# A change to a kernel

A Trainium2 kernel in Tile for eight cores. Each change is traced through the code before it is run; then its result is given, and at the end why.

## The inputs

From the reference program:

~~~python
kernel_name = 'mk_xattn_ffn_d1_seqx_r4_e438a9'
~~~

The reference program's inputs, by name, type and shape, before any split over the cores:

~~~text
x: bfloat16 [8, 512, 256]
ctx_1024: bfloat16 [8, 512, 256]
L0_xattn_Wq: bfloat16 [256, 256]
L0_xattn_bq: bfloat16 [256]
L0_xattn_Wk: bfloat16 [256, 256]
L0_xattn_bk: bfloat16 [256]
L0_xattn_Wv: bfloat16 [256, 256]
L0_xattn_bv: bfloat16 [256]
L0_xattn_gamma: bfloat16 [256]
L0_xattn_beta: bfloat16 [256]
L0_ffn_gate_w: bfloat16 [8, 256]
L0_ffn_expert_w: bfloat16 [8, 256, 256]
~~~

## The kernel

This version passes the check below.

~~~python
from concourse import bass, mybir
BF = mybir.dt.bfloat16
F32 = mybir.dt.float32
I32 = mybir.dt.int32
U32 = mybir.dt.uint32
ALU = mybir.AluOpType
AF = mybir.ActivationFunctionType
ET = mybir.EngineType
def input_shard_spec():
    sp = (("core_a", "core_b", "hbm"), None, None)
    return {"x": sp, "ctx_1024": sp}
def kernel(tc, ins, outs):
    nc = tc.nc
    with (
        tc.sbuf_pool(name="const", bufs=1) as cp,
        tc.sbuf_pool(name="work", bufs=2) as wp,
        tc.sbuf_pool(name="ptile", bufs=8) as pp,
        tc.psum_pool(name="psum", bufs=1) as sp,
        tc.manual_schedule(),
    ):
        _body(tc, nc, ins, outs[0], cp, wp, pp, sp)
def _body(tc, nc, ins, out, cp, wp, pp, sp):
    x, ctx = ins["x"], ins["ctx_1024"]
    x_sb = cp.tile([128, 4, 256], BF, name="x_sb")
    ctxT = cp.tile([128, 2, 512], BF, name="ctxT")
    wk = cp.tile([128, 2, 256], BF, name="wk")
    wq = cp.tile([128, 2, 256], BF, name="wq")
    wvT = cp.tile([128, 2, 256], BF, name="wvT")
    weT = cp.tile([128, 2, 2048], BF, name="weT")
    rows = cp.tile([1, 2, 16, 2, 16], BF, name="rows")
    bvb = cp.tile([128, 256], BF, name="bvb")
    wkD = cp.tile([128, 2, 16, 2, 16], BF, name="wkD")
    wqD = cp.tile([128, 2, 16, 2, 16], BF, name="wqD")
    gb = cp.tile([128, 2, 256], BF, name="gb")
    gw = cp.tile([8, 256], BF, name="gw")
    xr = x[0].rearrange("(c p) f -> p c f", p=128)
    nc.sync.dma_start(out=x_sb[:, 0, :], in_=xr[:, 0, :])
    nc.scalar.dma_start(out=wk[:], in_=ins["L0_xattn_Wk"][:, :].rearrange("(b p) i -> p b i", p=128))
    nc.sync.dma_start_transpose(out=ctxT[:], in_=ctx[0])
    nc.scalar.dma_start(out=wq[:], in_=ins["L0_xattn_Wq"][:, :].rearrange("(b p) i -> p b i", p=128))
    nc.scalar.dma_start(out=x_sb[:, 1, :], in_=xr[:, 1, :])
    nc.sync.dma_start_transpose(out=wvT[:], in_=ins["L0_xattn_Wv"][:, :])
    nc.sync.dma_start_transpose(out=weT[:], in_=ins["L0_ffn_expert_w"][:, :, :].rearrange("e f h -> (e f) h"))
    one1 = cp.tile([128, 128], BF, name="one1")
    onesm = cp.tile([128, 512], BF, name="onesm")
    ident = cp.tile([128, 128], BF, name="ident")
    negI = cp.tile([128, 128], BF, name="negI")
    iota8 = cp.tile([128, 8], F32, name="iota8")
    iotai = cp.tile([128, 8], I32, name="iotai")
    V = cp.tile([128, 4, 16, 32], BF, name="V")
    xb = cp.tile([128, 4, 256], BF, name="xb")
    st1 = cp.tile([128, 4, 6], F32, name="st1")
    mv1 = cp.tile([128, 4, 2], F32, name="mv1")
    rs1 = cp.tile([128, 4], F32, name="rs1")
    xn = cp.tile([128, 4, 256], BF, name="xn")
    KT = cp.tile([128, 4, 512], BF, name="KT")
    QT = cp.tile([128, 4, 512], BF, name="QT")
    xnT = cp.tile([128, 2, 512], BF, name="xnT")
    biasc = cp.tile([128, 8], F32, name="biasc")
    gT = cp.tile([128, 2, 8], BF, name="gT")
    warm = cp.tile([1, 1], F32, name="warm")
    mhalf = cp.tile([128, 4], F32, name="mhalf")
    chk = cp.tile([128, 4], F32, name="chk")
    okc = cp.tile([128, 4], F32, name="okc")
    o3 = cp.tile([128, 258], BF, name="o3")
    ev3 = cp.tile([128, 8, 258], BF, name="ev3")
    okm = cp.tile([128, 1], BF, name="okm")
    flag = cp.tile([1, 1], I32, name="flag")
    nc.vector.memset(one1[:], 1.0)
    nc.vector.memset(onesm[:], 1.0)
    nc.vector.memset(mhalf[:], -0.5)
    nc.scalar.activation(out=warm[:], in_=one1[0:1, 0:1], func=AF.Exp)
    nc.gpsimd.dma_start(out=rows[:, 0], in_=ins["L0_xattn_bk"][:].rearrange("(h d) -> h d", d=16).unsqueeze(1).to_broadcast([16, 2, 16]).unsqueeze(0))
    nc.gpsimd.dma_start(out=rows[:, 1], in_=ins["L0_xattn_bq"][:].rearrange("(h d) -> h d", d=16).unsqueeze(1).to_broadcast([16, 2, 16]).unsqueeze(0))
    nc.gpsimd.affine_select(out=ident[:], in_=one1[:], compare_op=ALU.is_equal, fill=0.0, base=0, pattern=[[-1, 128]], channel_multiplier=1)
    nc.gpsimd.dma_start(out=x_sb[:, 2:4, :], in_=xr[:, 2:4, :])
    nc.gpsimd.dma_start(out=bvb[:], in_=ins["L0_xattn_bv"][:].unsqueeze(0).to_broadcast([128, 256]))
    nc.vector.memset(V[:].rearrange("p a b c -> p (a b c)").bitcast(U32), 0)
    def rstd(dst, var):
        nc.vector.tensor_scalar_add(dst, var, 1e-5)
        nc.gpsimd.tensor_tensor(out=dst, in0=dst, in1=mhalf[:, 0 : dst.shape[1]], op=ALU.pow)
    def ln1a(cs):
        for c in cs:
            nc.vector.bn_stats(st1[:, c, :], x_sb[:, c, :])
        for c in cs:
            nc.vector.bn_aggr(mv1[:, c, :], st1[:, c, :])
        lo, hi = cs[0], cs[-1] + 1
        rstd(rs1[:, lo:hi], mv1[:, lo:hi, 1])
    def ln1b(c):
        nc.vector.tensor_scalar(out=xn[:, c, :], in0=x_sb[:, c, :], scalar1=mv1[:, c, 0:1], scalar2=rs1[:, c : c + 1], op0=ALU.subtract, op1=ALU.mult)
    def wdup(ps, dst, src, h0, h1, eng):
        n = (h1 - h0) * 32
        b0 = h0 // 8
        for kb in range(2):
            nc.tensor.matmul(
                ps[:, kb * n : (kb + 1) * n],
                lhsT=src[:, b0, kb * 128 : (kb + 1) * 128],
                rhs=ident[:, 16 * (h0 - 8 * b0) : 16 * (h1 - 8 * b0)].rearrange("p (h d) -> p h d", d=16).unsqueeze(2).to_broadcast([128, h1 - h0, 2, 16]),
                start=True, stop=True, skip_group_check=True,
            )
        if eng is None:
            return
        sv = ps[:, 0 : 2 * n].rearrange("p (k m) -> p k m", k=2)
        dv = dst[:, :, h0:h1].rearrange("p k h j d -> p k (h j d)")
        if eng == "act":
            nc.scalar.activation(out=dv, in_=sv, func=AF.Copy)
        else:
            nc.vector.tensor_copy(dv, sv)
    def bank(i, shape=(128, 512), dt=F32):
        return sp.tile(list(shape), dt, name="b%d" % i, offset=2048 * i)
    def wdev(ps, dst, c):
        nc.vector.tensor_copy(dst[:, :, 4 * c : 4 * c + 4].rearrange("p k h j d -> p k (h j d)"), ps[:, 0:256].rearrange("p (k m) -> p k m", k=2))
    def dup(ap, c):
        return ap[:, 4 * c : 4 * c + 4].rearrange("p h j d -> p (h j d)")
    def dummy(k, n=512, ps=None):
        ps = ps or bank(6)
        for _ in range(k):
            nc.tensor.matmul(ps[:, 0:n], lhsT=onesm[:, 0:128], rhs=onesm[:, 0:n], start=True, stop=True, skip_group_check=True)
    def biases(bps):
        for i in range(2):
            for c in range(4):
                j = 4 * i + c
                nc.tensor.matmul(bps[:, j : j + 1], lhsT=dup(rows[:, i], c), rhs=onesm[0:1, 0:1], start=True, stop=True, skip_group_check=True)
        nc.vector.tensor_copy(biasc[:], bps[:, 0:8])
    def xtr(b, cs):
        n = len(cs) * 128
        ps = bank(b, [128, 2, 256], BF)
        for i, c in enumerate(cs):
            for kb in range(2):
                nc.tensor.transpose(ps[:, kb, i * 128 : (i + 1) * 128], xn[:, c, kb * 128 : (kb + 1) * 128], ident[:])
        nc.vector.tensor_copy(xnT[:, :, cs[0] * 128 : (cs[-1] + 1) * 128], ps[:, :, 0:n])
    pairs = [(0, (0, 1, 2, 3), qq) for qq in range(4)]
    pairs += [(c, (2 * kp, 2 * kp + 1), qh) for c in range(1, 4) for qh in range(2) for kp in range(2)]
    NP = len(pairs)
    def qk(t, S, hls):
        c, kcs, qq = t
        w = 512 // len(kcs)
        for kk, kc in enumerate(kcs):
            for hl in hls:
                o = (hl % 2) * 512 + kk * w
                dst = S[hl // 2][:, o : o + w]
                src = QT[32 * hl : 32 * hl + 32, c, :]
                if c:
                    dst = dst.rearrange("p (q r) -> p q r", r=32)
                    src = src.rearrange("p (r q) -> p q r", q=16)[:, 8 * qq : 8 * qq + 8, :]
                else:
                    src = src[:, qq * 128 : (qq + 1) * 128]
                nc.tensor.matmul(dst, lhsT=KT[32 * hl : 32 * hl + 32, c, kc * 128 : (kc + 1) * 128], rhs=src, start=True, stop=True, skip_group_check=True, tile_position=(32 * hl, 0))
    ring = [0]
    def stile(j=None):
        if j is None:
            j = ring[0] = (ring[0] + 1) % 3
        return sp.tile([128, 1024], F32, name="S%d" % j, offset=4096 * j)
    def ex(S):
        P = pp.tile([128, 1024], BF, name="P")
        nc.scalar.activation(out=P[:], in_=S[:], func=AF.Exp, scale=0.5, bias=-24.0)
        return P
    def pv(acc, P, t):
        c, kcs, qq = t
        w = 512 // len(kcs)
        for kk, kc in enumerate(kcs):
            for hl in range(4):
                o = (hl % 2) * 512 + kk * w
                nc.tensor.matmul(acc[32 * hl : 32 * hl + 32, qq * w : (qq + 1) * w], lhsT=V[:, kc, 4 * c + hl, :], rhs=P[hl // 2][:, o : o + w], start=kc == 0, stop=kc == 3, tile_position=(0, 32 * hl), skip_group_check=True)
    def state(c):
        d = dict(
            zt=wp.tile([128, 16, 32], F32, name="zt"),
            rec=wp.tile([128, 16], F32, name="rec"),
            y=wp.tile([128, 256], BF, name="y"),
            s1=wp.tile([128, 12], F32, name="s1"),
            m1=wp.tile([128, 2], F32, name="m1"),
            r1=wp.tile([128, 1], F32, name="r1"),
            t=wp.tile([128, 256], F32, name="t"),
            x2=wp.tile([128, 256], BF, name="x2"),
            s2=wp.tile([128, 6], F32, name="s2"),
            m2=wp.tile([128, 2], F32, name="m2"),
            r2=wp.tile([128, 1], F32, name="r2"),
            sc=wp.tile([128, 8], F32, name="sc"),
            mx=wp.tile([128, 8], F32, name="mx"),
            ix=wp.tile([128, 8], U32, name="ix"),
            oh=wp.tile([128, 8], F32 if c >= 2 else BF, name="ohl" if c >= 2 else "oh"),
            xT=wp.tile([128, 2, 128], BF, name="xT"),
            o=wp.tile([128, 256], BF, name="o"),
            sm=wp.tile([128, 1], BF, name="sm"),
            nt=wp.tile([128, 256], BF, name="nt"),
            h=wp.tile([128, 256], BF, name="h"),
            xs=wp.tile([128, 256], F32, name="xs"),
            gj=wp.tile([128, 16], F32, name="gj"),
        )
        return d
    def z1(c, d, acc, h):
        zt, rec = d["zt"], d["rec"]
        q = slice(8 * h, 8 * h + 8)
        if c == 0:
            if h == 0:
                nc.vector.transpose(zt[:], acc[:].rearrange("p (r q) -> p q r", q=16))
        else:
            nc.vector.transpose(zt[:, q, :], acc[:, 256 * h : 256 * h + 256].rearrange("p (q r) -> p q r", r=32))
        nc.vector.reciprocal(rec[:, q], zt[:, q, 16])
    def z2(c, d, h, eng):
        zt, rec, y = d["zt"], d["rec"], d["y"]
        q = slice(8 * h, 8 * h + 8)
        f = slice(128 * h, 128 * h + 128)
        eng.tensor_tensor(out=zt[:, q, 0:16], in0=zt[:, q, 0:16], in1=rec[:, q].unsqueeze(2).to_broadcast([128, 8, 16]), op=ALU.mult)
        eng.tensor_tensor(out=y[:, f].rearrange("p (q d) -> p q d", d=16), in0=zt[:, q, 0:16], in1=xn[:, c, f].rearrange("p (q d) -> p q d", d=16), op=ALU.add)
    def z3(d, h):
        nc.vector.bn_stats(d["s1"][:, 6 * h : 6 * h + 6], d["y"][:, 128 * h : 128 * h + 128])
    def stat1(d):
        nc.vector.bn_aggr(d["m1"][:], d["s1"][:])
        rstd(d["r1"][:], d["m1"][:, 1:2])
    def guard(c, d):
        nc.vector.scalar_tensor_tensor(out=d["gj"][:], in0=d["zt"][:, :, 16], scalar=d["m1"][:, 1:2], in1=d["rec"][:], op0=ALU.add, op1=ALU.add, accum_out=chk[:, c : c + 1])
    def guard_row():
        nc.vector.tensor_scalar(out=okc[:], in0=chk[:], scalar1=1e30, scalar2=None, op0=ALU.is_le)
        with nc.allow_low_precision(reason="0 or 1"):
            nc.vector.tensor_reduce(out=o3[:, 256:258], in_=okc[:].unsqueeze(1).to_broadcast([128, 2, 4]), axis=mybir.AxisListType.X, op=ALU.min)
    def x2_pool(c, d):
        nc.vector.tensor_scalar(out=d["nt"][:], in0=d["y"][:], scalar1=d["m1"][:, 0:1], scalar2=d["r1"][:], op0=ALU.subtract, op1=ALU.mult)
        nc.gpsimd.tensor_tensor(out=d["t"][:], in0=d["nt"][:], in1=gb[:, 0, :], op=ALU.mult)
        nc.gpsimd.tensor_tensor(out=d["x2"][:], in0=d["t"][:], in1=xb[:, c, :], op=ALU.add)
    def x2_t(d):
        nc.vector.scalar_tensor_tensor(out=d["t"][:], in0=d["y"][:], scalar=d["m1"][:, 0:1], in1=gb[:, 0, :], op0=ALU.subtract, op1=ALU.mult)
    def x2_dve(c, d, acc_sum):
        with nc.allow_low_precision(reason="row sum feeds a bf16 matmul operand"):
            nc.vector.scalar_tensor_tensor(out=d["x2"][:], in0=d["t"][:], scalar=d["r1"][:], in1=xb[:, c, :], op0=ALU.mult, op1=ALU.add, accum_out=d["sm"][:] if acc_sum else None)
    def stat2(d):
        nc.vector.bn_stats(d["s2"][:], d["x2"][:])
        nc.vector.bn_aggr(d["m2"][:], d["s2"][:])
        rstd(d["r2"][:], d["m2"][:, 1:2])
    def hnorm(d):
        nc.vector.tensor_scalar(out=d["h"][:], in0=d["x2"][:], scalar1=d["m2"][:, 0:1], scalar2=d["r2"][:], op0=ALU.subtract, op1=ALU.mult)
        nc.gpsimd.tensor_tensor(out=d["xs"][:], in0=d["x2"][:], in1=d["h"][:], op=ALU.add)
    def htr(d):
        tp = bank(7, [128, 2, 128], BF)
        for kb in range(2):
            nc.tensor.transpose(tp[:, kb, :], d["h"][:, kb * 128 : (kb + 1) * 128], ident[:])
        nc.vector.tensor_copy(d["xT"][:], tp[:])
    def gate(d, gps):
        for kb in range(2):
            nc.tensor.matmul(gps, lhsT=d["xT"][:, kb, :], rhs=gT[:, kb, :], start=kb == 0, stop=kb == 1, skip_group_check=True)
        nc.vector.tensor_copy(d["sc"][:], gps)
        nc.vector.max(d["mx"][:], d["sc"][:])
        nc.vector.max_index(d["ix"][:], d["mx"][:], d["sc"][:])
        nc.vector.tensor_scalar(out=d["oh"][:], in0=iota8[:], scalar1=d["ix"][:, 0:1], scalar2=None, op0=ALU.is_equal)
    def ohb_mm(d, n):
        m = bank(7)
        for i in range(4):
            e = 4 * n + i
            nc.tensor.matmul(m[:, i * 128 : (i + 1) * 128], lhsT=d["oh"][:, e : e + 1].to_broadcast([128, 128]), rhs=ident[:], start=True, stop=True, skip_group_check=True)
        d["ohb"] = m
        if n == 0:
            d["xm"] = wp.tile([128, 2, 8, 128], BF, name="xm")
    def ohb_tt(d, n):
        for kb in range(2):
            nc.vector.tensor_tensor(
                out=d["xm"][:, kb, 4 * n : 4 * n + 4, :],
                in0=d["ohb"][:].rearrange("p (e q) -> p e q", e=4),
                in1=d["xT"][:, kb, :].unsqueeze(1).to_broadcast([128, 4, 128]),
                op=ALU.mult,
            )
    def experts_m(d, es):
        if 0 in es:
            d["sel"] = bank(7)[:, 0:256]
        for e in es:
            for kb in range(2):
                nc.tensor.matmul(d["sel"], lhsT=d["xm"][:, kb, e, :], rhs=weT[:, kb, e * 256 : (e + 1) * 256], start=e == 0 and kb == 0, stop=e == 7 and kb == 1, skip_group_check=True)
    def out_h(d):
        nc.vector.tensor_tensor(out=d["o"][:], in0=d["sel"], in1=d["xs"][:], op=ALU.add)
    def exp_mm(d, n, e_):
        for kb in range(2):
            nc.tensor.matmul(e_, lhsT=d["xT"][:, kb, :], rhs=weT[:, kb, n * 512 : (n + 1) * 512], start=kb == 0, stop=kb == 1, skip_group_check=True)
    def exp_sel(d, n, e_, eng):
        tmp = d["tmp%d" % n] = wp.tile([128, 2, 256], BF, name="tmp%d" % n)
        if eng == "act":
            for i in range(2):
                e = 2 * n + i
                nc.scalar.activation(out=tmp[:, i, :], in_=e_[:, i * 256 : (i + 1) * 256], func=AF.Copy, scale=d["oh"][:, e : e + 1])
        else:
            nc.vector.tensor_tensor(out=tmp[:], in0=e_.rearrange("p (e f) -> p e f", e=2), in1=d["oh"][:, 2 * n : 2 * n + 2].unsqueeze(2).to_broadcast([128, 2, 256]), op=ALU.mult)
    def exp_acc(d, n, sel, start, stop):
        for i in range(2):
            nc.tensor.matmul(sel, lhsT=ident[:], rhs=d["tmp%d" % n][:, i, :], start=start and i == 0, stop=stop and i == 1, skip_group_check=True)
    def send(c, d):
        every = wp.tile([128, 8, 256], BF, name="every")
        with tc.collective(replica_groups=[list(range(8))], shared_outs=[every[:]], sems=1) as cc:
            (recv,) = cc.sems
            cc.remote_dma_broadcast_einops(every[:], d["o"][:], remote_sem=recv, repeat="R p f -> S p R f")
            cc.wait_inc(recv, 16, acquire=[every[:]])
        nc.sync.dma_start(out=out[:, c * 128 : (c + 1) * 128, :].rearrange("r p f -> p r f"), in_=every[:])
    def wd(ps, dst, src, c, eng="dve"):
        wdup(ps, dst, src, 4 * c, 4 * c + 4, eng)
    def mbank():
        return bank(7)
    def kmm(i, c, ps, o=0, n=512):
        w, src = ((wkD, ctxT), (wqD, xnT))[i]
        for kb in range(2):
            nc.tensor.matmul(ps[:, 0:n], lhsT=dup(w[:, kb], c), rhs=src[:, kb, o : o + n], start=kb == 0, stop=kb == 1, skip_group_check=True)
    def kev(i, c, ps, o=0, n=512, eng="dve"):
        dst = (KT, QT)[i][:, c, o : o + n]
        bias = biasc[:, 4 * i + c : 4 * i + c + 1]
        if eng == "act":
            nc.scalar.activation(out=dst, in_=ps[:, 0:n], func=AF.Identity, bias=bias, scale=1.0)
        else:
            nc.vector.tensor_scalar(out=dst, in0=ps[:, 0:n], scalar1=bias, scalar2=None, op0=ALU.add)
    def vmm(kc, ps):
        for kb in range(2):
            nc.tensor.matmul(ps, lhsT=ctxT[:, kb, kc * 128 : (kc + 1) * 128], rhs=wvT[:, kb, :], start=kb == 0, stop=kb == 1, skip_group_check=True)
    def vev(kc, ps):
        nc.vector.tensor_tensor(out=V[:, kc, :, 0:16], in0=ps.rearrange("p (h d) -> p h d", h=16), in1=bvb[:].rearrange("p (h d) -> p h d", h=16), op=ALU.add)
    dummy(4)
    ln1a([0])
    wps = bank(4)
    wd(wps, wkD, wk, 0, "act")
    dummy(2)
    ln1b(0)
    biases(bank(7))
    nc.vector.bn_stats(st1[:, 1, :], x_sb[:, 1, :])
    xtr(3, [0])
    wps = bank(5)
    wd(wps, wqD, wq, 0, "act")
    b0, b1, b2 = bank(0), bank(1), bank(2)
    kmm(0, 0, b0, 0, 256)
    kev(0, 0, b0, 0, 256, "act")
    nc.vector.bn_stats(st1[:, 2, :], x_sb[:, 2, :])
    nc.vector.bn_aggr(mv1[:, 1, :], st1[:, 1, :])
    rstd(rs1[:, 1:2], mv1[:, 1:2, 1])
    kmm(0, 0, b1, 256, 256)
    kmm(1, 0, b2, 0, 128)
    kev(1, 0, b2, 0, 128)
    kev(0, 0, b1, 256, 256, "act")
    ln1b(1)
    S = [stile(0), stile(1)]
    qk(pairs[0], S, (0, 1))
    qk(pairs[0], S, (2, 3))
    nc.gpsimd.dma_start(out=gb[:, 0, :], in_=ins["L0_xattn_gamma"][:].unsqueeze(0).to_broadcast([128, 256]))
    nc.vector.bn_stats(st1[:, 3, :], x_sb[:, 3, :])
    for c in (2, 3):
        nc.vector.bn_aggr(mv1[:, c, :], st1[:, c, :])
    xtr(4, [1])
    rstd(rs1[:, 2:4], mv1[:, 2:4, 1])
    b5 = bank(5)
    dummy(2, 512, b5)
    kmm(1, 0, b5, 128, 128)
    kev(1, 0, b5, 128, 128)
    nc.gpsimd.dma_start(out=gb[:, 1, :], in_=ins["L0_xattn_beta"][:].unsqueeze(0).to_broadcast([128, 256]))
    dummy(2, 512)
    ln1b(2)
    ln1b(3)
    nc.gpsimd.dma_start(out=gw[:], in_=ins["L0_ffn_gate_w"][:, :])
    nc.gpsimd.iota(iotai[:], [[1, 8]], base=0, channel_multiplier=0)
    T = {}
    D = {}
    accs = {}
    Ps = {}
    def do_pv(k):
        c = pairs[k][0]
        if c not in accs:
            accs[c] = bank(6)
        pv(accs[c], Ps[k], pairs[k])
    def slot(n):
        if n == 0:
            T["wk"] = bank(7)
            wd(T["wk"], wkD, wk, 1, None)
            T["wq"] = bank(4)
            wd(T["wq"], wqD, wq, 1, None)
        elif n == 1:
            xtr(6, [2, 3])
            wdev(T["wk"], wkD, 1)
            T["m"] = bank(5)
            kmm(1, 0, T["m"], 256, 256)
            kev(1, 0, T["m"], 256, 256)
        elif n == 2:
            wdev(T["wq"], wqD, 1)
            T["k"] = bank(6)
            kmm(0, 1, T["k"])
        elif n == 3:
            kev(0, 1, T["k"])
            T["q"] = bank(7)
            kmm(1, 1, T["q"])
        elif n == 4:
            kev(1, 1, T["q"])
            T["v0"] = bank(4)
            vmm(0, T["v0"][:, 0:256])
            vmm(1, T["v0"][:, 256:512])
        elif n == 5:
            vev(0, T["v0"][:, 0:256])
            vev(1, T["v0"][:, 256:512])
            T["v1"] = bank(7)
            vmm(2, T["v1"][:, 0:256])
            vmm(3, T["v1"][:, 256:512])
            nc.vector.memset(V[:, :, :, 16:17], 1.0)
        elif n == 6:
            vev(2, T["v1"][:, 0:256])
            vev(3, T["v1"][:, 256:512])
            for c in range(4):
                nc.gpsimd.tensor_tensor(out=xb[:, c, :], in0=x_sb[:, c, :], in1=gb[:, 1, :], op=ALU.add)
        elif n == 7:
            do_pv(0)
            T["m"] = bank(7)
            wd(T["m"], wkD, wk, 2)
            nc.vector.tensor_copy(iota8[:], iotai[:])
            nc.vector.tensor_scalar(out=negI[:], in0=ident[:], scalar1=-1.0 / 256.0, scalar2=None, op0=ALU.mult)
        elif n == 8:
            do_pv(1)
            do_pv(2)
            T["m"] = bank(7)
            wd(T["m"], wqD, wq, 2)
        elif n == 9:
            do_pv(3)
            T["m"] = bank(7)
            kmm(0, 2, T["m"])
            kev(0, 2, T["m"])
        elif n == 10:
            d = D[0] = state(0)
            z1(0, d, accs[0], 0)
            z1(0, d, accs[0], 1)
            z2(0, d, 0, nc.gpsimd)
            z2(0, d, 1, nc.gpsimd)
            T["m"] = bank(7)
            kmm(1, 2, T["m"])
            kev(1, 2, T["m"])
        elif n == 11:
            do_pv(4)
            T["m"] = bank(7)
            wd(T["m"], wkD, wk, 3)
        elif n == 12:
            do_pv(5)
            z3(D[0], 0)
            z3(D[0], 1)
            stat1(D[0])
            T["m"] = bank(7)
            wd(T["m"], wqD, wq, 3)
        elif n == 13:
            D[1] = state(1)
            z1(1, D[1], accs[1], 0)
            T["m"] = bank(7)
            kmm(0, 3, T["m"])
            x2_pool(0, D[0])
            z2(1, D[1], 0, nc.gpsimd)
            kev(0, 3, T["m"])
        elif n == 14:
            do_pv(6)
            T["m"] = bank(7)
            kmm(1, 3, T["m"])
            kev(1, 3, T["m"])
        elif n == 15:
            stat2(D[0])
            z3(D[1], 0)
            gps = bank(7)
            for b in range(2):
                nc.tensor.matmul(gps[:, b * 8 : b * 8 + 8], lhsT=gw[:, b * 128 : (b + 1) * 128], rhs=ident[0:8, 0:8], start=True, stop=True, skip_group_check=True)
            nc.vector.tensor_copy(gT[:], gps[:, 0:16].rearrange("p (b e) -> p b e", b=2))
        elif n == 16:
            do_pv(7)
            hnorm(D[0])
            z1(1, D[1], accs[1], 1)
            z2(1, D[1], 1, nc.gpsimd)
        elif n == 17:
            htr(D[0])
        elif n == 18:
            do_pv(8)
            gate(D[0], bank(7)[:, 0:8])
            z3(D[1], 1)
            stat1(D[1])
        elif n == 19:
            guard(0, D[0])
            ohb_mm(D[0], 0)
            ohb_tt(D[0], 0)
            x2_pool(1, D[1])
        elif n == 20:
            do_pv(9)
            D[2] = state(2)
            z1(2, D[2], accs[2], 0)
            z2(2, D[2], 0, nc.gpsimd)
        elif n == 21:
            ohb_mm(D[0], 1)
            ohb_tt(D[0], 1)
            stat2(D[1])
        elif n == 22:
            do_pv(10)
            z3(D[2], 0)
            hnorm(D[1])
            experts_m(D[0], range(0, 3))
        elif n == 23:
            experts_m(D[0], range(3, 8))
        elif n == 24:
            do_pv(11)
            out_h(D[0])
            send(0, D[0])
            z1(2, D[2], accs[2], 1)
            htr(D[1])
            z2(2, D[2], 1, nc.vector)
            z3(D[2], 1)
            stat1(D[2])
        elif n == 25:
            gate(D[1], bank(7)[:, 0:8])
            guard(1, D[1])
            guard(2, D[2])
            x2_t(D[2])
            x2_dve(2, D[2], False)
        elif n == 26:
            do_pv(12)
            ohb_mm(D[1], 0)
            ohb_tt(D[1], 0)
        elif n == 27:
            stat2(D[2])
            ohb_mm(D[1], 1)
            ohb_tt(D[1], 1)
        elif n == 28:
            do_pv(13)
            D[3] = state(3)
            z1(3, D[3], accs[3], 0)
            z2(3, D[3], 0, nc.gpsimd)
            hnorm(D[2])
            experts_m(D[1], range(0, 3))
        elif n == 29:
            experts_m(D[1], range(3, 8))
        elif n == 30:
            do_pv(14)
            out_h(D[1])
            send(1, D[1])
            htr(D[2])
            z3(D[3], 0)
        elif n == 31:
            gate(D[2], bank(7)[:, 0:8])
    for k in range(NP):
        nS = None
        early_ = k < 3
        P0 = ex(S[0])
        if k + 1 < NP:
            if early_:
                nS = [stile(0), stile(1)]
            else:
                if k == 3:
                    ring[0] = 1
                nS = [stile(), stile()]
            qk(pairs[k + 1], nS, (0, 1) if early_ else (0, 1, 2, 3))
        slot(2 * k)
        P1 = ex(S[1])
        if early_:
            qk(pairs[k + 1], nS, (2, 3))
        Ps[k] = (P0, P1)
        S = nS
        slot(2 * k + 1)
    d2, d3 = D[2], D[3]
    do_pv(15)
    z1(3, d3, accs[3], 1)
    z2(3, d3, 1, nc.vector)
    z3(d3, 1)
    stat1(d3)
    x2_t(d3)
    b2 = [bank(2), bank(3), bank(4), bank(5)]
    sel2 = bank(2 + 4 - 6)
    for n in range(4):
        exp_mm(d2, n, b2[n][:])
        exp_sel(d2, n, b2[n][:], "act")
    x2_dve(3, d3, True)
    guard(3, d3)
    guard_row()
    for n in range(4):
        exp_acc(d2, n, sel2[:, 0:256], n == 0, n == 3)
    m = mbank()
    for kb in range(2):
        sl = m[:, kb * 128 : (kb + 1) * 128]
        nc.tensor.matmul(sl, lhsT=d3["x2"][:, kb * 128 : (kb + 1) * 128], rhs=ident[:], start=True, stop=False, skip_group_check=True)
        nc.tensor.matmul(sl, lhsT=d3["sm"][:].to_broadcast([128, 128]), rhs=negI[:], start=False, stop=True, skip_group_check=True)
    nc.vector.tensor_copy(d3["xT"][:], m[:, 0:256].rearrange("p (k q) -> p k q", k=2))
    d2["sel"] = sel2[:, 0:256]
    out_h(d2)
    b3 = [bank(2), bank(3), bank(4), bank(5)]
    gate(d3, mbank()[:, 0:8])
    stat2(d3)
    send(2, d2)
    sel = bank(1)[:, 0:256]
    nc.tensor.matmul(sel, lhsT=ident[:], rhs=d3["x2"][:], start=True, stop=False, skip_group_check=True)
    for n in range(4):
        exp_mm(d3, n, b3[n][:])
        exp_sel(d3, n, b3[n][:], ("dve", "act")[n % 2])
    for n in range(4):
        exp_acc(d3, n, sel, False, n == 3)
    mr = wp.tile([128, 1], F32, name="mr")
    xq = wp.tile([128, 256], BF, name="xq")
    nc.vector.tensor_tensor(out=mr[:], in0=d3["m2"][:, 0:1], in1=d3["r2"][:], op=ALU.mult)
    nc.vector.tensor_scalar(out=xq[:], in0=d3["x2"][:], scalar1=mr[:], scalar2=None, op0=ALU.subtract)
    nc.vector.scalar_tensor_tensor(out=o3[:, 0:256], in0=sel, scalar=d3["r2"][:], in1=xq[:], op0=ALU.mult, op1=ALU.add)
    with tc.collective(replica_groups=[list(range(8))], shared_outs=[ev3[:]], sems=1) as cc:
        (recv,) = cc.sems
        cc.remote_dma_broadcast_einops(ev3[:], o3[:], remote_sem=recv, repeat="R p f -> S p R f")
        cc.wait_inc(recv, 16, acquire=[ev3[:]])
    nc.sync.dma_start(out=out[:, 384:512, :].rearrange("r p f -> p r f"), in_=ev3[:, :, 0:256])
    with nc.allow_low_precision(reason="0 or 1"):
        nc.vector.tensor_reduce(out=okm[:], in_=ev3[:, :, 256], axis=mybir.AxisListType.X, op=ALU.min)
    fps = bank(7)[0:1, 0:1]
    nc.tensor.matmul(fps, lhsT=okm[:], rhs=onesm[:, 0:1], start=True, stop=True, skip_group_check=True)
    nc.vector.tensor_scalar(out=flag[:], in0=fps, scalar1=127.5, scalar2=None, op0=ALU.is_lt)
    fv = nc.values_load(flag[:], min_val=0, max_val=1)
    QTf = QT[:].rearrange("p c q -> p (c q)")
    KTf = KT[:].rearrange("p c q -> p (c q)")
    xnf = xn[:].rearrange("p c f -> p (c f)")
    xbf = xb[:].rearrange("p c f -> p (c f)")
    def exact_chunk(c, V2, oall):
        Qc = wp.tile([128, 512], BF, name="e_q")
        Kc = wp.tile([128, 512], BF, name="e_k")
        Vc = wp.tile([128, 4, 128], BF, name="e_v")
        nc.gpsimd.tensor_copy(Qc[:], QTf[:, bass.ds(c * 512, 512)])
        nc.gpsimd.tensor_copy(Kc[:], KTf[:, bass.ds(c * 512, 512)])
        nc.gpsimd.tensor_copy(Vc[:], V2[:].rearrange("p k h d -> p k (h d)")[:, :, bass.ds(c * 128, 128)])
        acc = bank(6)
        for hl in range(4):
            g = slice(32 * hl, 32 * hl + 32)
            for qt in range(4):
                S = bank(qt % 2)
                nc.tensor.matmul(S[:], lhsT=Qc[g, qt * 128 : (qt + 1) * 128], rhs=Kc[g, :], start=True, stop=True, skip_group_check=True, tile_position=(32 * hl, 0))
                s_ok = wp.tile([128, 512], F32, name="e_ok")
                okn = wp.tile([128, 512], I32, name="e_okn")
                mxr = wp.tile([128, 1], F32, name="e_mx")
                P = wp.tile([128, 512], BF, name="e_p")
                PT = wp.tile([128, 4, 128], BF, name="e_pt")
                nc.gpsimd.memset(s_ok[:], float("-inf"))
                s_sb = wp.tile([128, 512], F32, name="e_s")
                nc.scalar.activation(out=s_sb[:], in_=S[:], func=AF.Copy)
                nc.vector.tensor_tensor(out=okn[:], in0=s_sb[:], in1=s_sb[:], op=ALU.is_equal)
                nc.vector.copy_predicated(s_ok[:], okn[:], s_sb[:])
                nc.vector.tensor_reduce(out=mxr[:], in_=s_ok[:], axis=mybir.AxisListType.X, op=ALU.max)
                nc.gpsimd.tensor_scalar(out=mxr[:], in0=mxr[:], scalar1=-0.5, scalar2=None, op0=ALU.mult)
                nc.scalar.activation(out=P[:], in_=s_ok[:], func=AF.Exp, bias=mxr[:], scale=0.5)
                tp = bank(2 + qt % 2, [128, 4, 128], BF)
                for kc in range(4):
                    nc.tensor.transpose(tp[:, kc, :], P[:, kc * 128 : (kc + 1) * 128], ident[:])
                nc.vector.tensor_copy(PT[:], tp[:])
                for kc in range(4):
                    nc.tensor.matmul(acc[g, qt * 128 : (qt + 1) * 128], lhsT=Vc[:, kc, g], rhs=PT[:, kc, :], start=kc == 0, stop=kc == 3, tile_position=(0, 32 * hl), skip_group_check=True)
        d = state(3)
        zt, rec, y = d["zt"], d["rec"], d["y"]
        za = wp.tile([128, 16, 16], F32, name="e_za")
        zb = wp.tile([128, 16, 16], F32, name="e_zb")
        zok = wp.tile([128, 16, 16], I32, name="e_zok")
        nc.vector.transpose(zt[:], acc[:].rearrange("p (r q) -> p q r", q=16))
        nc.vector.reciprocal(rec[:], zt[:, :, 16])
        nc.vector.tensor_tensor(out=za[:], in0=zt[:, :, 0:16], in1=rec[:].unsqueeze(2).to_broadcast([128, 16, 16]), op=ALU.mult)
        nc.vector.tensor_tensor(out=zok[:], in0=za[:], in1=za[:], op=ALU.is_equal)
        nc.gpsimd.memset(zb[:], 0.0)
        nc.vector.copy_predicated(zb[:], zok[:], za[:])
        nc.vector.tensor_tensor(out=y[:], in0=zb[:].rearrange("p q d -> p (q d)"), in1=xnf[:, bass.ds(c * 256, 256)], op=ALU.add)
        z3(d, 0)
        z3(d, 1)
        stat1(d)
        x2_t(d)
        nc.vector.scalar_tensor_tensor(out=d["x2"][:], in0=d["t"][:], scalar=d["r1"][:], in1=xbf[:, bass.ds(c * 256, 256)], op0=ALU.mult, op1=ALU.add)
        stat2(d)
        hnorm(d)
        htr(d)
        gate(d, bank(7)[:, 0:8])
        d["oh"] = wp.tile([128, 8], BF, name="oh")
        nc.vector.tensor_scalar(out=d["oh"][:], in0=iota8[:], scalar1=d["ix"][:, 0:1], scalar2=None, op0=ALU.is_equal)
        for n in range(2):
            ohb_mm(d, n)
            ohb_tt(d, n)
        experts_m(d, range(8))
        nc.vector.tensor_tensor(out=oall[:, bass.ds(c * 256, 256)], in0=d["sel"], in1=d["xs"][:], op=ALU.add)
    with tc.If(fv != 0, preferred_fallthrough_block=False):
        V2 = cp.tile([128, 4, 16, 32], BF, name="V2")
        vok = cp.tile([128, 4, 16, 32], mybir.dt.int16, name="vok")
        oall = cp.tile([128, 1024], BF, name="oall")
        eall = cp.tile([128, 8, 1024], BF, name="eall")
        nc.vector.tensor_tensor(out=vok[:], in0=V[:], in1=V[:], op=ALU.is_equal)
        nc.vector.memset(V2[:].rearrange("p a b c -> p (a b c)").bitcast(U32), 0)
        nc.vector.copy_predicated(V2[:], vok[:], V[:])
        with tc.For_i(0, 4, 1) as c:
            exact_chunk(c, V2, oall)
        with tc.collective(replica_groups=[list(range(8))], shared_outs=[eall[:]], sems=1) as cc:
            (recv,) = cc.sems
            cc.remote_dma_broadcast_einops(eall[:], oall[:], remote_sem=recv, repeat="R p f -> S p R f")
            cc.wait_inc(recv, 16, acquire=[eall[:]])
        for c in range(4):
            nc.sync.dma_start(out=out[:, c * 128 : (c + 1) * 128, :].rearrange("r p f -> p r f"), in_=eall[:, :, c * 256 : (c + 1) * 256])
~~~

## The check

Each version is built for the chip and then run in the instruction-level simulator with its race detector on. The run must end, and the outputs must be finite and agree with the reference within bounds. A version can fail by a data race, a semaphore race, a deadlock, NaN or inf, wrong values, a read of memory that it has not written, or a refusal by the build. The simulator fills memory that was never written with NaN and refuses most reads of bytes that still belong to an earlier tile. Tile gives a tile its slot at its first write; tiles of one tag take their slots in the order in which the code first writes them, while other ready work may be reordered; a deadlock over slots is found when the kernel is built. The race detector takes semaphore waits and drains, with what follows from them, as order. Queue order serves between TensorE's matmuls and transposes, except in the row-tile case below; on another engine it does not order a compute instruction's write after an earlier compute instruction's read, whatever the distance. It also counts as data races, when nothing orders them, two engines on one PSUM bank and 32-partition quadrant, reads included; two matmuls from different row tiles of one tiling mode into one bank and quadrant; and two Pool instructions in which different Q7 cores both read or both write the same 16 partitions, the cores being counted from each operand's start partition. A wait on an engine's compute instruction covers its earlier compute instructions. Most reads of SBUF or PSUM bytes last written under another tensor's name are refused, padding included.

## Change 1, to the kernel above

~~~diff
--- before.py
+++ after.py
@@ -63,7 +63,8 @@
     chk = cp.tile([128, 4], F32, name="chk")
     okc = cp.tile([128, 4], F32, name="okc")
     o3 = cp.tile([128, 258], BF, name="o3")
-    ev3 = cp.tile([128, 8, 258], BF, name="ev3")
+    everys = [cp.tile([128, 8, 258 if c == 3 else 256], BF, name="ev%d" % c) for c in range(4)]
+    ev3 = everys[3]
     okm = cp.tile([128, 1], BF, name="okm")
     flag = cp.tile([1, 1], I32, name="flag")
     nc.vector.memset(one1[:], 1.0)
@@ -164,28 +165,28 @@
                 nc.tensor.matmul(acc[32 * hl : 32 * hl + 32, qq * w : (qq + 1) * w], lhsT=V[:, kc, 4 * c + hl, :], rhs=P[hl // 2][:, o : o + w], start=kc == 0, stop=kc == 3, tile_position=(0, 32 * hl), skip_group_check=True)
     def state(c):
         d = dict(
-            zt=wp.tile([128, 16, 32], F32, name="zt"),
-            rec=wp.tile([128, 16], F32, name="rec"),
-            y=wp.tile([128, 256], BF, name="y"),
-            s1=wp.tile([128, 12], F32, name="s1"),
-            m1=wp.tile([128, 2], F32, name="m1"),
-            r1=wp.tile([128, 1], F32, name="r1"),
-            t=wp.tile([128, 256], F32, name="t"),
-            x2=wp.tile([128, 256], BF, name="x2"),
-            s2=wp.tile([128, 6], F32, name="s2"),
-            m2=wp.tile([128, 2], F32, name="m2"),
-            r2=wp.tile([128, 1], F32, name="r2"),
-            sc=wp.tile([128, 8], F32, name="sc"),
-            mx=wp.tile([128, 8], F32, name="mx"),
-            ix=wp.tile([128, 8], U32, name="ix"),
-            oh=wp.tile([128, 8], F32 if c >= 2 else BF, name="ohl" if c >= 2 else "oh"),
-            xT=wp.tile([128, 2, 128], BF, name="xT"),
-            o=wp.tile([128, 256], BF, name="o"),
-            sm=wp.tile([128, 1], BF, name="sm"),
-            nt=wp.tile([128, 256], BF, name="nt"),
-            h=wp.tile([128, 256], BF, name="h"),
-            xs=wp.tile([128, 256], F32, name="xs"),
-            gj=wp.tile([128, 16], F32, name="gj"),
+            zt=wp.tile([128, 16, 32], F32, name="zt%d" % c),
+            rec=wp.tile([128, 16], F32, name="rec%d" % c),
+            y=wp.tile([128, 256], BF, name="y%d" % c),
+            s1=wp.tile([128, 12], F32, name="s1%d" % c),
+            m1=wp.tile([128, 2], F32, name="m1%d" % c),
+            r1=wp.tile([128, 1], F32, name="r1%d" % c),
+            t=wp.tile([128, 256], F32, name="t%d" % c),
+            x2=wp.tile([128, 256], BF, name="x2%d" % c),
+            s2=wp.tile([128, 6], F32, name="s2%d" % c),
+            m2=wp.tile([128, 2], F32, name="m2%d" % c),
+            r2=wp.tile([128, 1], F32, name="r2%d" % c),
+            sc=wp.tile([128, 8], F32, name="sc%d" % c),
+            mx=wp.tile([128, 8], F32, name="mx%d" % c),
+            ix=wp.tile([128, 8], U32, name="ix%d" % c),
+            oh=wp.tile([128, 8], F32 if c >= 2 else BF, name="oh%d" % c),
+            xT=wp.tile([128, 2, 128], BF, name="xT%d" % c),
+            o=wp.tile([128, 256], BF, name="o%d" % c),
+            sm=wp.tile([128, 1], BF, name="sm%d" % c),
+            nt=wp.tile([128, 256], BF, name="nt%d" % c),
+            h=wp.tile([128, 256], BF, name="h%d" % c),
+            xs=wp.tile([128, 256], F32, name="xs%d" % c),
+            gj=wp.tile([128, 16], F32, name="gj%d" % c),
         )
         return d
     def z1(c, d, acc, h):
@@ -230,8 +231,8 @@
     def hnorm(d):
         nc.vector.tensor_scalar(out=d["h"][:], in0=d["x2"][:], scalar1=d["m2"][:, 0:1], scalar2=d["r2"][:], op0=ALU.subtract, op1=ALU.mult)
         nc.gpsimd.tensor_tensor(out=d["xs"][:], in0=d["x2"][:], in1=d["h"][:], op=ALU.add)
-    def htr(d):
-        tp = bank(7, [128, 2, 128], BF)
+    def htr(d, b=7):
+        tp = bank(b, [128, 2, 128], BF)
         for kb in range(2):
             nc.tensor.transpose(tp[:, kb, :], d["h"][:, kb * 128 : (kb + 1) * 128], ident[:])
         nc.vector.tensor_copy(d["xT"][:], tp[:])
@@ -242,25 +243,23 @@
         nc.vector.max(d["mx"][:], d["sc"][:])
         nc.vector.max_index(d["ix"][:], d["mx"][:], d["sc"][:])
         nc.vector.tensor_scalar(out=d["oh"][:], in0=iota8[:], scalar1=d["ix"][:, 0:1], scalar2=None, op0=ALU.is_equal)
-    def ohb_mm(d, n):
-        m = bank(7)
-        for i in range(4):
-            e = 4 * n + i
-            nc.tensor.matmul(m[:, i * 128 : (i + 1) * 128], lhsT=d["oh"][:, e : e + 1].to_broadcast([128, 128]), rhs=ident[:], start=True, stop=True, skip_group_check=True)
-        d["ohb"] = m
-        if n == 0:
+    def ohb_mm(d, es):
+        if 0 in es:
+            d["ohb"] = bank(7, [128, 8, 128], BF)
             d["xm"] = wp.tile([128, 2, 8, 128], BF, name="xm")
+        for e in es:
+            nc.tensor.transpose(d["ohb"][:, e, :], d["oh"][:, e : e + 1].to_broadcast([128, 128]), ident[:])
     def ohb_tt(d, n):
         for kb in range(2):
             nc.vector.tensor_tensor(
                 out=d["xm"][:, kb, 4 * n : 4 * n + 4, :],
-                in0=d["ohb"][:].rearrange("p (e q) -> p e q", e=4),
+                in0=d["ohb"][:, 4 * n : 4 * n + 4, :],
                 in1=d["xT"][:, kb, :].unsqueeze(1).to_broadcast([128, 4, 128]),
                 op=ALU.mult,
             )
-    def experts_m(d, es):
+    def experts_m(d, es, b=7):
         if 0 in es:
-            d["sel"] = bank(7)[:, 0:256]
+            d["sel"] = bank(b)[:, 0:256]
         for e in es:
             for kb in range(2):
                 nc.tensor.matmul(d["sel"], lhsT=d["xm"][:, kb, e, :], rhs=weT[:, kb, e * 256 : (e + 1) * 256], start=e == 0 and kb == 0, stop=e == 7 and kb == 1, skip_group_check=True)
@@ -280,13 +279,11 @@
     def exp_acc(d, n, sel, start, stop):
         for i in range(2):
             nc.tensor.matmul(sel, lhsT=ident[:], rhs=d["tmp%d" % n][:, i, :], start=start and i == 0, stop=stop and i == 1, skip_group_check=True)
-    def send(c, d):
-        every = wp.tile([128, 8, 256], BF, name="every")
-        with tc.collective(replica_groups=[list(range(8))], shared_outs=[every[:]], sems=1) as cc:
-            (recv,) = cc.sems
-            cc.remote_dma_broadcast_einops(every[:], d["o"][:], remote_sem=recv, repeat="R p f -> S p R f")
-            cc.wait_inc(recv, 16, acquire=[every[:]])
-        nc.sync.dma_start(out=out[:, c * 128 : (c + 1) * 128, :].rearrange("r p f -> p r f"), in_=every[:])
+    def send(c, o, eng):
+        ev = everys[c]
+        cc.remote_dma_broadcast_einops(ev[:], o[:], remote_sem=cc.sems[c], repeat="R p f -> S p R f")
+        cc.wait_inc(cc.sems[c], 16, acquire=[ev[:]])
+        eng.dma_start(out=out[:, c * 128 : (c + 1) * 128, :].rearrange("r p f -> p r f"), in_=ev[:, :, 0:256])
     def wd(ps, dst, src, c, eng="dve"):
         wdup(ps, dst, src, 4 * c, 4 * c + 4, eng)
     def mbank():
@@ -348,6 +345,8 @@
     ln1b(3)
     nc.gpsimd.dma_start(out=gw[:], in_=ins["L0_ffn_gate_w"][:, :])
     nc.gpsimd.iota(iotai[:], [[1, 8]], base=0, channel_multiplier=0)
+    cctx = tc.collective(replica_groups=[list(range(8))], shared_outs=[e[:] for e in everys], sems=4)
+    cc = cctx.__enter__()
     T = {}
     D = {}
     accs = {}
@@ -411,45 +410,45 @@
             kmm(0, 2, T["m"])
             kev(0, 2, T["m"])
         elif n == 10:
+            T["m"] = bank(7)
+            kmm(1, 2, T["m"])
+            kev(1, 2, T["m"])
             d = D[0] = state(0)
             z1(0, d, accs[0], 0)
             z1(0, d, accs[0], 1)
             z2(0, d, 0, nc.gpsimd)
             z2(0, d, 1, nc.gpsimd)
-            T["m"] = bank(7)
-            kmm(1, 2, T["m"])
-            kev(1, 2, T["m"])
         elif n == 11:
             do_pv(4)
             T["m"] = bank(7)
             wd(T["m"], wkD, wk, 3)
         elif n == 12:
             do_pv(5)
+            T["m"] = bank(7)
+            wd(T["m"], wqD, wq, 3)
             z3(D[0], 0)
             z3(D[0], 1)
             stat1(D[0])
-            T["m"] = bank(7)
-            wd(T["m"], wqD, wq, 3)
         elif n == 13:
+            T["m"] = bank(7)
+            kmm(0, 3, T["m"])
+            kev(0, 3, T["m"])
             D[1] = state(1)
             z1(1, D[1], accs[1], 0)
-            T["m"] = bank(7)
-            kmm(0, 3, T["m"])
             x2_pool(0, D[0])
             z2(1, D[1], 0, nc.gpsimd)
-            kev(0, 3, T["m"])
         elif n == 14:
             do_pv(6)
             T["m"] = bank(7)
             kmm(1, 3, T["m"])
             kev(1, 3, T["m"])
         elif n == 15:
-            stat2(D[0])
-            z3(D[1], 0)
             gps = bank(7)
             for b in range(2):
                 nc.tensor.matmul(gps[:, b * 8 : b * 8 + 8], lhsT=gw[:, b * 128 : (b + 1) * 128], rhs=ident[0:8, 0:8], start=True, stop=True, skip_group_check=True)
             nc.vector.tensor_copy(gT[:], gps[:, 0:16].rearrange("p (b e) -> p b e", b=2))
+            stat2(D[0])
+            z3(D[1], 0)
         elif n == 16:
             do_pv(7)
             hnorm(D[0])
@@ -464,65 +463,58 @@
             stat1(D[1])
         elif n == 19:
             guard(0, D[0])
-            ohb_mm(D[0], 0)
-            ohb_tt(D[0], 0)
             x2_pool(1, D[1])
         elif n == 20:
             do_pv(9)
+            ohb_mm(D[0], range(8))
+            ohb_tt(D[0], 0)
+            ohb_tt(D[0], 1)
+        elif n == 21:
             D[2] = state(2)
             z1(2, D[2], accs[2], 0)
             z2(2, D[2], 0, nc.gpsimd)
-        elif n == 21:
-            ohb_mm(D[0], 1)
-            ohb_tt(D[0], 1)
-            stat2(D[1])
         elif n == 22:
             do_pv(10)
+            stat2(D[1])
+            experts_m(D[0], (0, 1))
+        elif n == 23:
+            experts_m(D[0], (2, 3))
             z3(D[2], 0)
-            hnorm(D[1])
-            experts_m(D[0], range(0, 3))
-        elif n == 23:
-            experts_m(D[0], range(3, 8))
         elif n == 24:
             do_pv(11)
+            experts_m(D[0], (4, 5))
+            hnorm(D[1])
+        elif n == 25:
+            experts_m(D[0], (6, 7))
+            z1(2, D[2], accs[2], 1)
+            z2(2, D[2], 1, nc.vector)
+        elif n == 26:
+            do_pv(12)
             out_h(D[0])
-            send(0, D[0])
-            z1(2, D[2], accs[2], 1)
-            htr(D[1])
-            z2(2, D[2], 1, nc.vector)
+            send(0, D[0]["o"], nc.sync)
             z3(D[2], 1)
             stat1(D[2])
-        elif n == 25:
-            gate(D[1], bank(7)[:, 0:8])
-            guard(1, D[1])
-            guard(2, D[2])
+        elif n == 27:
+            htr(D[1])
             x2_t(D[2])
-            x2_dve(2, D[2], False)
-        elif n == 26:
-            do_pv(12)
-            ohb_mm(D[1], 0)
-            ohb_tt(D[1], 0)
-        elif n == 27:
-            stat2(D[2])
-            ohb_mm(D[1], 1)
-            ohb_tt(D[1], 1)
         elif n == 28:
             do_pv(13)
+            gate(D[1], bank(7)[:, 0:8])
+            x2_dve(2, D[2], False)
+        elif n == 29:
+            stat2(D[2])
             D[3] = state(3)
             z1(3, D[3], accs[3], 0)
             z2(3, D[3], 0, nc.gpsimd)
-            hnorm(D[2])
-            experts_m(D[1], range(0, 3))
-        elif n == 29:
-            experts_m(D[1], range(3, 8))
         elif n == 30:
             do_pv(14)
-            out_h(D[1])
-            send(1, D[1])
-            htr(D[2])
+            ohb_mm(D[1], range(8))
+            hnorm(D[2])
+            ohb_tt(D[1], 0)
+            ohb_tt(D[1], 1)
+        elif n == 31:
+            htr(D[2], 4)
             z3(D[3], 0)
-        elif n == 31:
-            gate(D[2], bank(7)[:, 0:8])
     for k in range(NP):
         nS = None
         early_ = k < 3
@@ -545,36 +537,46 @@
     d2, d3 = D[2], D[3]
     do_pv(15)
     z1(3, d3, accs[3], 1)
+    gate(d2, bank(7)[:, 0:8])
     z2(3, d3, 1, nc.vector)
     z3(d3, 1)
     stat1(d3)
     x2_t(d3)
-    b2 = [bank(2), bank(3), bank(4), bank(5)]
-    sel2 = bank(2 + 4 - 6)
+    for c in range(1, 4):
+        guard(c, D[c])
+    guard_row()
+    b2 = [bank(0), bank(1), bank(2), bank(3)]
     for n in range(4):
         exp_mm(d2, n, b2[n][:])
         exp_sel(d2, n, b2[n][:], "act")
+    experts_m(D[1], range(8), 5)
     x2_dve(3, d3, True)
-    guard(3, d3)
-    guard_row()
-    for n in range(4):
+    sel2 = bank(4)
+    for n in range(2):
         exp_acc(d2, n, sel2[:, 0:256], n == 0, n == 3)
     m = mbank()
     for kb in range(2):
         sl = m[:, kb * 128 : (kb + 1) * 128]
         nc.tensor.matmul(sl, lhsT=d3["x2"][:, kb * 128 : (kb + 1) * 128], rhs=ident[:], start=True, stop=False, skip_group_check=True)
         nc.tensor.matmul(sl, lhsT=d3["sm"][:].to_broadcast([128, 128]), rhs=negI[:], start=False, stop=True, skip_group_check=True)
+    out_h(D[1])
+    send(1, D[1]["o"], nc.sync)
     nc.vector.tensor_copy(d3["xT"][:], m[:, 0:256].rearrange("p (k q) -> p k q", k=2))
+    gate(d3, bank(6)[:, 0:8])
+    stat2(d3)
+    b3 = [bank(0), bank(1), bank(2), bank(3)]
+    sel = bank(5)[:, 0:256]
+    nc.tensor.matmul(sel, lhsT=ident[:], rhs=d3["x2"][:], start=True, stop=False, skip_group_check=True)
+    exp_mm(d3, 0, b3[0][:])
+    exp_mm(d3, 1, b3[1][:])
+    for n in range(2, 4):
+        exp_acc(d2, n, sel2[:, 0:256], n == 0, n == 3)
     d2["sel"] = sel2[:, 0:256]
     out_h(d2)
-    b3 = [bank(2), bank(3), bank(4), bank(5)]
-    gate(d3, mbank()[:, 0:8])
-    stat2(d3)
-    send(2, d2)
-    sel = bank(1)[:, 0:256]
-    nc.tensor.matmul(sel, lhsT=ident[:], rhs=d3["x2"][:], start=True, stop=False, skip_group_check=True)
+    send(2, d2["o"], nc.sync)
+    exp_mm(d3, 2, b3[2][:])
+    exp_mm(d3, 3, b3[3][:])
     for n in range(4):
-        exp_mm(d3, n, b3[n][:])
         exp_sel(d3, n, b3[n][:], ("dve", "act")[n % 2])
     for n in range(4):
         exp_acc(d3, n, sel, False, n == 3)
@@ -583,11 +585,8 @@
     nc.vector.tensor_tensor(out=mr[:], in0=d3["m2"][:, 0:1], in1=d3["r2"][:], op=ALU.mult)
     nc.vector.tensor_scalar(out=xq[:], in0=d3["x2"][:], scalar1=mr[:], scalar2=None, op0=ALU.subtract)
     nc.vector.scalar_tensor_tensor(out=o3[:, 0:256], in0=sel, scalar=d3["r2"][:], in1=xq[:], op0=ALU.mult, op1=ALU.add)
-    with tc.collective(replica_groups=[list(range(8))], shared_outs=[ev3[:]], sems=1) as cc:
-        (recv,) = cc.sems
-        cc.remote_dma_broadcast_einops(ev3[:], o3[:], remote_sem=recv, repeat="R p f -> S p R f")
-        cc.wait_inc(recv, 16, acquire=[ev3[:]])
-    nc.sync.dma_start(out=out[:, 384:512, :].rearrange("r p f -> p r f"), in_=ev3[:, :, 0:256])
+    send(3, o3, nc.sync)
+    cctx.__exit__(None, None, None)
     with nc.allow_low_precision(reason="0 or 1"):
         nc.vector.tensor_reduce(out=okm[:], in_=ev3[:, :, 256], axis=mybir.AxisListType.X, op=ALU.min)
     fps = bank(7)[0:1, 0:1]
@@ -651,11 +650,11 @@
         hnorm(d)
         htr(d)
         gate(d, bank(7)[:, 0:8])
-        d["oh"] = wp.tile([128, 8], BF, name="oh")
+        d["oh"] = wp.tile([128, 8], BF, name="e_oh")
         nc.vector.tensor_scalar(out=d["oh"][:], in0=iota8[:], scalar1=d["ix"][:, 0:1], scalar2=None, op0=ALU.is_equal)
-        for n in range(2):
-            ohb_mm(d, n)
-            ohb_tt(d, n)
+        ohb_mm(d, range(8))
+        ohb_tt(d, 0)
+        ohb_tt(d, 1)
         experts_m(d, range(8))
         nc.vector.tensor_tensor(out=oall[:, bass.ds(c * 256, 256)], in0=d["sel"], in1=d["xs"][:], op=ALU.add)
     with tc.If(fv != 0, preferred_fallthrough_block=False):
~~~

### Trace

1. Hunks in order.
 - `everys`: three `[128, 8, 256]` BF tiles and one `[128, 8, 258]` in pool `const`; `ev3 = everys[3]`.
 - `state(c)`: every tag gets suffix c; pool `work` has `bufs=2`.
 - `htr(d, b=7)` and `experts_m(d, es, b=7)`: bank becomes an argument.
 - `ohb_mm`: eight PE transposes into one BF bank-7 tile replace two fp32 matmul batches.
 - `send`: one shared collective `cc`, semaphore `cc.sems[c]`; tile `every` goes.
 - `cctx.__enter__()` before the main loop, `__exit__` after `send(3, ...)`.
 - Slots 10 to 31: reordered.
 - Tail: banks 0-3 for `b2` and `b3`, 4 for `sel2`, 5 for D[1]'s `sel` and the last `sel`, 6 for `gate(d3)`.
 - Fallback: tag `e_oh`, the new `ohb_mm` call.

2. Space, bytes per partition, each tile rounded to 32. `const`: the twelve load and weight tiles, `x_sb` to `gw`, give 23552. The rest up to `flag`: `one1`, `onesm`, `ident`, `negI` 1792; iotas 64; `V` 4096; `xb` 2048; `st1`, `mv1`, `rs1` 160; `xn` 2048; `KT`, `QT` 8192; `xnT` 2048; six small ones 192; `o3` 544; everys 3*4096+4128 = 16416; `okm`, `flag` 64; sum 37664. Fallback `V2`, `vok`, `oall`, `eall`: 26624. Total 87840.

3. `work`: one state is 2048+64+512+64+32+32+1024+512+7*32+512+512+32+512+512+1024+64 = 7680; four states, two slots: 61440. `xm` 8192, `tmp0..3` 8192, `mr` and `xq` 1088, the `e_` tiles 14400*2 = 28800. Sum 107712. `ptile`: 8*2048 = 16384. Grand total 211936. The Trainium skill gives about 208 KiB usable. It fits by about 900 bytes even counting tiles never written (`nt2`, `nt3`, `sm0..2` and the `o3` of `work`). The margin is thin, and any builder constant would eat from it.

4. Tags. D[0]..D[3] each own their tags, so delayed readers keep their data: `guard(1..3)` in the tail reads `zt`, `rec`, `m1` of D[1], D[2], D[3]; z2 rewrites only columns 0:16, and guard reads column 16. `chk[:, 0]` comes from slot 19, columns 1-3 from the tail, all before `guard_row`. `xm` is still shared with two slots: D[0] at slot 20, D[1] at slot 30; a third use exists only in the fallback, after both are consumed. No slot cycle.

5. Is the new `ohb_mm` legal? `bank(7, [128, 8, 128], BF)` is 8*128*2 = 2048 bytes, exactly one bank. Input `d["oh"][:, e:e+1].to_broadcast([128, 128])` is BF for c = 0 and 1 and for `e_oh`; c = 2, 3 hold F32 `oh` but never call it in the main path. Output dtype equals input dtype, as the skill requires of transposes. out[m, q] = oh[q, e], the same mask as before. Runs of 128 elements start on 4-byte boundaries and are even, so the paired 2-byte writes land at their own addresses. The PSUM page says a transpose clears the bank's bits; nothing accumulates here. `ohb_tt` reads one PSUM and one SBUF input on DVE: legal.

6. Bank 7 over the slots. n=17 htr, 18 gate, 20 ohb with both `ohb_tt`, 22-25 `experts_m(D[0])` with start at e=0 and stop at e=7, read by `out_h` at 26. Does anything write bank 7 between 22 and 26? Slots 22, 24 and 26 call `do_pv` (bank 6), the others only DVE or Pool work. None, so the partial sum survives. Then 27 htr(D[1]), 28 gate, 30 ohb(D[1]); `m` and `gate(d2)` follow in the tail.

7. Bank 6. c=2 owns pairs 8 to 11. `z1(2, .., 0)` at 21 follows `do_pv(9)` at 20; half 1 at 25 follows `do_pv(11)` at 24; `do_pv(12)` at 26 first writes the next tile. c=3: `z1` half 0 at 29 after `do_pv(13)` at 28; half 1 after `do_pv(15)`. Each old accumulator is read in code before its successor's first write.

8. `htr(D[2], 4)` at slot 31: could bank 4 hold live scores? At k=3 ring is set to 1, so pair 4 takes (S2, S0), pair 5 (S1, S2), pair 6 (S0, S1), period 3. Pair 15 takes (S0, S1), banks 0-3. S2 last served pair 14 and was consumed by its `ex`. Bank 4 is free, and `h` came at slot 30.

9. Tail banks. `b2` on 0-3: pair 15's scores were read by both `ex` calls. `experts_m(D[1], range(8), 5)`: bank 5 was S2. `sel2` on 4: first written after htr's copy to `xT2`. `exp_acc` n=0,1 then n=2,3 accumulate in bank 4; the matmuls between them target 7, 6, 5, 0 and 1. `gate(d3, bank(6))` follows the last z1. `sel` on 5 first written after `out_h(D[1])` in code. b3[n] is written after `exp_sel(d2, n)` read b2[n]. Tile waits on each release, and no old reader comes after a new first write, so this is acyclic.

10. Moved reads. `hnorm(D[1])` at 24 after `stat2` at 22 after `x2_pool` at 19. `x2_dve(2)` at 28 after `x2_t` at 27 and `stat1` at 26. `gate(d2)` before `exp_sel(d2)`. `out_h(D[1])` needs `xs1`, written at 24. `gT` is written at 15, read first at 18. Slots 10, 12 and 13 swap independent DVE work around K/Q production; kmm precedes kev each time.

11. Collective. Previously every send had its own enter and exit; now four semaphores serve one send each: `wait_inc(cc.sems[c], 16, acquire=[ev[:]])` with c = 0, 1, 2, 3, same count as the earlier one-shot wait. No semaphore is reused, so an increment of one send cannot satisfy another's wait. Each `ev` is written by one broadcast only, so nobody overwrites a buffer still being stored out. All cores issue 0, 1, 2, 3 in the same order, so no cross-core cycle. The stores follow the acquire. `send` resolves `cc` as the enclosing variable; the fallback rebinds it after the last call.

12. Does opening early expose the weight transposes to remote signals? The hang page warns of crossbar transposes together with remote writes in flight, semaphore-only writes included. Tile serializes transposes against remote-DMA sends; the first data send, slot 26, comes long after weT is used at slot 22. How the ready signals are placed is not on the page.

13. Fallback: `ohb_mm(d, range(8))` then both `ohb_tt`, then `experts_m` on a new bank-7 tile; `e_oh` is written before use. `state(3)` inside the loop shares tags with finished D[3] tiles.

14. Weighing: no fault was followed to an end. The riskiest new access is the shared `ev` buffers under one long collective, closed by a distinct semaphore and buffer per send with `wait_inc` before each store; second is the SBUF margin of about 900 bytes, closed by the sum. The forecast is that it passes.

Verdict before the run: it passes the check (chance of passing: 73 in 100).

### Result

The version passed the check.

## Why change 1 passed

A near version deadlocked:

~~~text
concourse.bass_interp.DeadlockException: Deadlock detected!
Tile zt_914 (needed by I-936, InstStreamTranspose from kernel.py::199) is waiting for a slot of tag 'zt' (without tag= or offset=, a tile's tag is its name) of pool 'work' (bufs=2); all of that tag's slots are held by zt_576, zt_746.
If the tiles on a line above must be live at the same time, raise bufs= for their tag or give some of them another tag.
Core 0, ins I-937, InstReciprocal from kernel.py::200 deadlocked waiting for instruction I-936, InstStreamTranspose from kernel.py::199 to complete in instruction I-937
[cut]
~~~

From that version to this one (the hunks that bear on the fault; one other is left out):

~~~diff
--- before.py
+++ after.py
@@ -166,26 +166,26 @@
     def state(c):
         d = dict(
-            zt=wp.tile([128, 16, 32], F32, name="zt"),
-            rec=wp.tile([128, 16], F32, name="rec"),
-            y=wp.tile([128, 256], BF, name="y"),
-            s1=wp.tile([128, 12], F32, name="s1"),
-            m1=wp.tile([128, 2], F32, name="m1"),
-            r1=wp.tile([128, 1], F32, name="r1"),
-            t=wp.tile([128, 256], F32, name="t"),
-            x2=wp.tile([128, 256], BF, name="x2"),
-            s2=wp.tile([128, 6], F32, name="s2"),
-            m2=wp.tile([128, 2], F32, name="m2"),
-            r2=wp.tile([128, 1], F32, name="r2"),
-            sc=wp.tile([128, 8], F32, name="sc"),
-            mx=wp.tile([128, 8], F32, name="mx"),
-            ix=wp.tile([128, 8], U32, name="ix"),
-            oh=wp.tile([128, 8], F32 if c >= 2 else BF, name="ohl" if c >= 2 else "oh"),
-            xT=wp.tile([128, 2, 128], BF, name="xT"),
+            zt=wp.tile([128, 16, 32], F32, name="zt%d" % c),
+            rec=wp.tile([128, 16], F32, name="rec%d" % c),
+            y=wp.tile([128, 256], BF, name="y%d" % c),
+            s1=wp.tile([128, 12], F32, name="s1%d" % c),
+            m1=wp.tile([128, 2], F32, name="m1%d" % c),
+            r1=wp.tile([128, 1], F32, name="r1%d" % c),
+            t=wp.tile([128, 256], F32, name="t%d" % c),
+            x2=wp.tile([128, 256], BF, name="x2%d" % c),
+            s2=wp.tile([128, 6], F32, name="s2%d" % c),
+            m2=wp.tile([128, 2], F32, name="m2%d" % c),
+            r2=wp.tile([128, 1], F32, name="r2%d" % c),
+            sc=wp.tile([128, 8], F32, name="sc%d" % c),
+            mx=wp.tile([128, 8], F32, name="mx%d" % c),
+            ix=wp.tile([128, 8], U32, name="ix%d" % c),
+            oh=wp.tile([128, 8], F32 if c >= 2 else BF, name="oh%d" % c),
+            xT=wp.tile([128, 2, 128], BF, name="xT%d" % c),
             o=wp.tile([128, 256], BF, name="o%d" % c),
-            sm=wp.tile([128, 1], BF, name="sm"),
-            nt=wp.tile([128, 256], BF, name="nt"),
-            h=wp.tile([128, 256], BF, name="h"),
-            xs=wp.tile([128, 256], F32, name="xs"),
-            gj=wp.tile([128, 16], F32, name="gj"),
+            sm=wp.tile([128, 1], BF, name="sm%d" % c),
+            nt=wp.tile([128, 256], BF, name="nt%d" % c),
+            h=wp.tile([128, 256], BF, name="h%d" % c),
+            xs=wp.tile([128, 256], F32, name="xs%d" % c),
+            gj=wp.tile([128, 16], F32, name="gj%d" % c),
         )
         return d
~~~

The easiest place to break was the move of `guard(1, D[1])` and `guard(2, D[2])` from slot 25 to the tail loop `for c in range(1, 4): guard(c, D[c])`. `guard` reads `d["zt"][:, :, 16]`, `d["rec"]` and `d["m1"]`, so D[1]'s and D[2]'s tiles now live past slot 29, where `z1(3, D[3], accs[3], 0)` first writes D[3]'s `zt`.

Pool `work` has `bufs=2`. What holds is `name="zt%d" % c`: one tag per chunk, so D[3] never waits for D[1]'s or D[2]'s release.

The near version differs from the passing one in these names and in one hunk that is not printed. With one tag `zt`, D[0]'s slot is free after `guard(0, D[0])` at slot 19; D[1] and D[2] then fill both slots. Its message says zt_914 waits for tag `zt`, held by zt_576 and zt_746. Likely these are D[3], D[1] and D[2], and I-936 is the `nc.vector.transpose` in `z1`. The guards that would release them stand later on the same engine, whose order `tc.manual_schedule()` fixes, so the wait is circular.

The rule is in the message: tiles of one tag live together need that many slots. In the kernel before the change, the guards at slot 25 preceded D[3]'s z1 at slot 28, which kept two slots enough.

The trace in hindsight. The forecast was right. Step 4 decided it: it named the delayed guard reads and the tags of D[0] to D[3], though step 14 ranked other places as riskier.

Step 6 is false in "the others only DVE or Pool work": slots 23 and 25 issue TensorE matmuls, `experts_m(D[0], (2, 3))` and `experts_m(D[0], (6, 7))`. They go to bank 7 but belong to the same accumulation group, so its finding stands.

The space sums of steps 2 and 3 recount to 211936 bytes with about 900 spare. The pass settles that the build found room and no slot cycle. It does not settle step 12's doubt about ready signals beside weight transposes on a chip: not run.

To carry over. When a read of a pooled tile is moved later, count for its tag the tiles live at each later tile's first write, and compare with `bufs`. Where `tc.manual_schedule()` fixes the engine's order, as here, a reader queued on the same engine behind that first write cannot release the slot.
